# Ordering of the attention-output and softmax-denominator halves of PSUM banks 6 and 7 across PE, Activation and DVE

A Trainium2 kernel in raw Bass, reviewed for correctness before it was run.

## The reference

~~~python
import numpy as np
import jax
import jax.numpy as jnp
def _softmax(x, axis=-1):
    return jax.nn.softmax(x, axis=axis)
def _gelu(x):
    return jax.nn.gelu(x, approximate=True)
def _silu(x):
    return jax.nn.silu(x)
def _sigmoid(x):
    return jax.nn.sigmoid(x)
def _layernorm(x, axis=-1, eps=1e-05):
    m = jnp.mean(x, axis=axis, keepdims=True)
    v = jnp.var(x, axis=axis, keepdims=True)
    return (x - m) / jnp.sqrt(v + eps)
def _scatter_add(tgt, idx, src, axis=0):
    return tgt.at[idx].add(src)
def _segment_sum(src, seg, n):
    return jax.ops.segment_sum(src, seg, n)
kernel_name = 'mk_prb_d1_jaxref_r8_73d949'
def setup_inputs(seed: int=0):
    np.random.seed(seed)
    _w = jnp.asarray
    def _L0_attn_setup():
        import jax, jax.numpy as jnp
        import numpy as np
        from math import sqrt
        ROPE_BASE = 6000.0
        def _rope_tables(seq_len, rope_dim, dtype):
            inv_freq = 1.0 / ROPE_BASE ** (jnp.arange(0, rope_dim, 2, dtype=jnp.float32) / rope_dim)
            t = jnp.arange(seq_len, dtype=jnp.float32)
            freqs = jnp.outer(t, inv_freq)
            emb = jnp.concatenate([freqs, freqs], axis=-1)
            return (jnp.cos(emb).astype(dtype), jnp.sin(emb).astype(dtype))
        def _rotate_half(x):
            x1, x2 = jnp.split(x, 2, axis=-1)
            return jnp.concatenate([-x2, x1], axis=-1)
        key = jax.random.key(seed)
        k1, k2, k3 = jax.random.split(key, 3)
        B, S, D = (2, 256, 128)
        H, DK = (16, 64)
        x = jax.random.normal(k1, (B, S, D), dtype=jnp.float32)
        W_qkv = jax.random.normal(k2, (3, H, DK, D), dtype=jnp.float32) * 0.02
        W_o = jax.random.normal(k3, (D, H * DK), dtype=jnp.float32) * 0.02
        return {'x': x, 'W_qkv': W_qkv, 'W_o': W_o}
    _L0_attn_in = _L0_attn_setup()
    def _L0_ffn_setup():
        import jax, jax.numpy as jnp
        import numpy as np
        TOP_K = 2
        key = jax.random.key(seed)
        ks = jax.random.split(key, 5)
        B, T, D, F, E = (2, 256, 128, 512, 8)
        x = jax.random.normal(ks[0], (B, T, D), dtype=jnp.float32)
        router_w = jax.random.normal(ks[1], (D, E + 1), dtype=jnp.float32) * 0.02
        router_b = jax.random.normal(ks[2], (E + 1,), dtype=jnp.float32) * 0.02
        w1 = jax.random.normal(ks[3], (E, D, F), dtype=jnp.float32) * 0.02
        w2 = jax.random.normal(ks[4], (E, F, D), dtype=jnp.float32) * 0.02
        return {'x': x, 'router_w': router_w, 'router_b': router_b, 'w1': w1, 'w2': w2}
    _L0_ffn_in = _L0_ffn_setup()
    _d = {'L0_attn_x': _L0_attn_in['x'], 'L0_attn_W_qkv': _L0_attn_in['W_qkv'], 'L0_attn_W_o': _L0_attn_in['W_o'], 'L0_ffn_router_w': _L0_ffn_in['router_w'], 'L0_ffn_router_b': _L0_ffn_in['router_b'], 'L0_ffn_w1': _L0_ffn_in['w1'], 'L0_ffn_w2': _L0_ffn_in['w2']}
    _x0 = _d['L0_attn_x']
    _d['L0_attn_x'] = jax.random.normal(jax.random.fold_in(jax.random.key(seed), 1), (32, 256, 128), dtype=_x0.dtype)
    del _x0
    return _d
def reference(L0_attn_x, L0_attn_W_qkv, L0_attn_W_o, L0_ffn_router_w, L0_ffn_router_b, L0_ffn_w1, L0_ffn_w2):
    def _L0_attn_ref(x, W_qkv, W_o):
        import jax, jax.numpy as jnp
        import numpy as np
        from math import sqrt
        ROPE_BASE = 6000.0
        def _rope_tables(seq_len, rope_dim, dtype):
            inv_freq = 1.0 / ROPE_BASE ** (jnp.arange(0, rope_dim, 2, dtype=jnp.float32) / rope_dim)
            t = jnp.arange(seq_len, dtype=jnp.float32)
            freqs = jnp.outer(t, inv_freq)
            emb = jnp.concatenate([freqs, freqs], axis=-1)
            return (jnp.cos(emb).astype(dtype), jnp.sin(emb).astype(dtype))
        def _rotate_half(x):
            x1, x2 = jnp.split(x, 2, axis=-1)
            return jnp.concatenate([-x2, x1], axis=-1)
        B, S, D = x.shape
        _, H, DK, _ = W_qkv.shape
        rope_dim = DK // 2
        qkv = jnp.einsum('bsm,qhdm->bqhsd', x, W_qkv)
        cos, sin = _rope_tables(S, rope_dim, x.dtype)
        qk = qkv[:, :2, :, :, :rope_dim]
        qk_rot = qk * cos + _rotate_half(qk) * sin
        qkv = qkv.at[:, :2, :, :, :rope_dim].set(qk_rot)
        Q, K, V = (qkv[:, 0], qkv[:, 1], qkv[:, 2])
        scores = jnp.einsum('bhqd,bhkd->bhqk', Q, K)
        causal = jnp.triu(jnp.ones((S, S), dtype=bool), k=1)
        scores = jnp.where(causal, -jnp.inf, scores) / sqrt(DK)
        attn = jax.nn.softmax(scores, axis=-1)
        out = jnp.einsum('bhqk,bhkd->bhqd', attn, V)
        out = out.transpose(0, 2, 1, 3).reshape(B, S, H * DK)
        return jnp.einsum('bsh,dh->bsd', out, W_o)
    def _L0_ffn_ref(x, router_w, router_b, w1, w2):
        import jax, jax.numpy as jnp
        import numpy as np
        TOP_K = 2
        E = w1.shape[0]
        logits = x @ router_w + router_b
        probs = jax.nn.softmax(logits, axis=-1)
        top_v, top_i = jax.lax.top_k(probs, TOP_K)
        gates = jnp.sum(jax.nn.one_hot(top_i, E + 1, dtype=x.dtype) * top_v[..., None], axis=-2)
        h = jax.nn.gelu(jnp.einsum('btd,edf->ebtf', x, w1), approximate=False)
        y = jnp.einsum('ebtf,efd->ebtd', h, w2)
        out = jnp.einsum('bte,ebtd->btd', gates[..., :E], y) + gates[..., E:] * x
        return out
    x = L0_attn_x
    xn = _layernorm(x, axis=-1)
    x = x + _L0_attn_ref(xn, L0_attn_W_qkv, L0_attn_W_o) + _L0_ffn_ref(xn, L0_ffn_router_w, L0_ffn_router_b, L0_ffn_w1, L0_ffn_w2)
    return x
_drawn_inputs = setup_inputs
def setup_inputs(seed=0):
    import zlib
    import numpy as np
    out = dict(_drawn_inputs(seed))
    spreads = {}
    factors = {'L0_ffn_router_b': 4.64,
     'L0_ffn_w1': 5.693,
     'L0_ffn_w2': 5.602,
     'L0_attn_W_qkv': 2.808,
     'L0_attn_W_o': 2.831}
    for name, (base, spread) in spreads.items():
        noise = np.random.default_rng([zlib.crc32(name.encode()), seed]).standard_normal(out[name].shape)
        drawn = base * np.exp(spread * noise) if base else spread * noise
        out[name] = jnp.asarray(drawn.astype(out[name].dtype))
    for name, factor in factors.items():
        out[name] = (out[name] * factor).astype(out[name].dtype)
    return out
~~~

## The kernel before

This version failed with a data race:

~~~text
PsumBankConflict: PSUM bank conflict (core 0): Activation READ(bank7) and the earlier PE WRITE(bank7) both use PSUM bank 7, partitions 0-31, and nothing orders them: the earlier instruction is PE instruction #524 and engine Activation is only synchronized with PE instructions through #517. Two engines may not access one 2048-byte PSUM bank within the same 32-partition quadrant at the same time, reads included and whether or not their bytes overlap (here partitions 0-63 on PE and 0-127 on Activation): the bank is one single-ported RAM per partition and the hardware does not arbitrate. On trn2 the NEFF runs to completion and NRT reports TRAINIUM_NC_ERROR_TYPE_PSUM_COLLISION (NRT_EXEC_COMPLETED_WITH_ERR, code 1004), a colliding read can return corrupted data and a colliding Activation or DVE write is mostly dropped; measured for every pairing of a PE write, an Activation read or write and a DVE read or write in one block, clean across quadrants and across banks. Order the two with a semaphore wait, or put them on different banks. (neuron-cc's scheduler fences such pairs, in a pass concourse does not run; Tile serializes the accesses to each PSUM bank.)
Prior Instruction I-7248 :  PE Matmult out=[dt.float32@bank7_set+384:[[512, 64], [1, 128]]] in=[dt.float16@ident_h_set:[[128, 128], [1, 128]], dt.float16@inv_parts_set+29:[[32, 128], [0, 64]]] start_tensor_calc=False stop_tensor_calc=True tile_size=(128, 64) tile_position=(0, 0) 
[cut]
~~~

Parts that the change does not touch are left out, as marked.

~~~python
from contextlib import ExitStack
import concourse.bass as bass
from concourse import mybir
F32 = mybir.dt.float32
F16 = mybir.dt.float16
I16 = mybir.dt.int16
I32 = mybir.dt.int32
ALU = mybir.AluOpType
ACT = mybir.ActivationFunctionType
AX = mybir.AxisListType
P = 128
B, SEQ, D = 32, 256, 128
H, DK = 16, 64
ROPE = DK // 2
E, F = 8, 512
NT = B * SEQ // P
TPS = SEQ // P
GRP = 4
NG = H // GRP
FB = F // P
TOP = 2
MID = B // 2
PER = NT // MID
EARLY = 4
ET = 2 * P
MAX_T = NT * P // ET
TILES = TOP * NT * P // ET + E
SPARE = P
ROWS = SPARE + TILES * ET
BODY = 4
BITS = E.bit_length() - 1
BACKS = 4
LC = 16
NL = NT // LC
LQ = LC // 4
W_SCALE = 64.0
UNSCALE = 1.0 / W_SCALE
EPS = 1e-5
MASKED = 3.0e38
PW = P + 2 * P
PROLOGUE = [("rest", 0), ("rest", 1), ("rope", 0), ("rope", 1), ("rest", 2), ("rest", 3), ("rope", 2), ("rope", 3),
            ("v_low", 0), ("v_low", 1)]
BESIDE = [
# ... lines 44 to 48 left out
SEND_AT = [1, 3, 5, 7, 9, 11, 13, 15]
DISPATCH_AT = [0, 8]
GATHER_AT = [1, 3, 5, 7, 9, 9, 11, 13]
COMBINE_AT = [3, 5, 7, 9, 11, 12, 13, 15]
NEXT = ("rest", "rope", "v_low")
PJ_BANKS = 2
ROPES = 4
STACKED = 16
LO_HI = ((1, 0), (0, 1), (0, 0))
T_LAG, OUT_LAG, INV_LAG, PV_LAG, O_LAG, SCALE_LAG, SPLIT_LAG = 3, 4, 4, 5, 6, 7, 8
SUMS = 8
OPENING, FORMER, TURN, REOPEN, LATTER, FINAL = range(6)
FILLS = (OPENING, REOPEN)
# ... lines 62 to 69 left out
FULL = len(units_of(LATTER))
OPEN = len(PROLOGUE) + len(units_of(OPENING))
# ... lines 72 to 74 left out
def attention_and_experts(nc, x, wqk, wvo, rw, rb, experts, tables, sorted_x, sorted_y, out):
    with ExitStack() as ctx:
        def sb(name, shape, dt):
            return ctx.enter_context(nc.sbuf_tensor(name, shape, dt))
        def sem(name):
            return ctx.enter_context(nc.semaphore(name))
# ... lines 81 to 160 left out
        bank = [ctx.enter_context(nc.psum_tensor(f"bank{i}", [P, 512], F32)) for i in range(8)]
        PJ, SC, TP = bank[0:2], bank[2:4], bank[4:6]
        PV = [b[:, 0:SEQ] for b in bank[6:8]]
        INV = [b[:, SEQ:2 * SEQ] for b in bank[6:8]]
        LG = bank[6:8]
        XB, HB, YB = bank[0:2], bank[2:6], bank[6:8]
# ... lines 167 to 183 left out
        k_stacked = [sem(f"k_stacked{r}") for r in range(GRP)]
        s_ready, s_masked, exp_done, inv_done, t_ready, pv_done = (sem(n) for n in (
            "s_ready", "s_masked", "exp_done", "inv_done", "t_ready", "pv_done"))
        inv_hi, inv_ready, inv_turned = (sem(n) for n in ("inv_hi", "inv_ready", "inv_turned"))
        t_out = [sem("t_out_dve"), sem("t_out_act")]
        o_out, o_scaled, o_hi, o_done = sem("o_out"), sem("o_scaled"), sem("o_hi"), sem("o_done")
        y_done = sem("y_done")
        early_scaled, early_low = sem("early_scaled"), sem("early_low")
# ... lines 192 to 200 left out
        MADE = 7
        ZEROED = 3 + E + 1 + 3
# ... lines 203 to 208 left out
        WQK = [(4 * unit + c, head_rows(unit, c)) for unit in range(4) for c in range(4)]
# ... lines 210 to 249 left out
        def _(sp):
# ... lines 251 to 299 left out
            def store_former(b):
                u = b - MID
                sp.wait_ge(combined, TOP * PER * u + TOP * TPS)
                tiles_at = slice(TPS * u, TPS * u + TPS) if isinstance(u, int) else bass.ds(TPS * u, TPS)
                sp.dma_start(out_tiles[:, tiles_at, :], acc[:, tiles_at, :]).then_inc(stored, 16)
            def store_own(b):
                sp.wait_ge(y_done, TPS * b + TPS)
                tiles_at = slice(TPS * b, TPS * b + TPS) if isinstance(b, int) else bass.ds(TPS * b, TPS)
                sp.dma_start(out_tiles[:, tiles_at, :], acc[:, tiles_at, :]).then_inc(stored, 16)
            former_samples(sp, sample)
            def load(i, k):
                at = SPARE + i * ET
                sp.dma_start(xs[k], sorted_x[at:at + ET, :].rearrange("(k p) d -> p k d", p=P) if isinstance(i, int) else
                             sorted_x[bass.ds(at, ET), :].rearrange("(k p) d -> p k d", p=P)).then_inc(xs_in[k], 16)
            sp.wait_ge(sent, 16 * TOP * NT)
# ... lines 315 to 317 left out
            def body(n, last):
                for k in range(BODY):
# ... lines 320 to 324 left out
                    at = SPARE + i * ET
                    rows = sorted_y[at:at + ET, :] if isinstance(i, int) else sorted_y[bass.ds(at, ET), :]
                    sp.dma_start(rows.rearrange("(k p) d -> p k d", p=P), ys[k % 2]).then_inc(ys_out[k % 2], 16)
            with sp.Fori(0, TILES // BODY - 1) as n:
# ... lines 329 to 334 left out
        def _(pool):
# ... lines 336 to 366 left out
            def rope_add(j, m):
                if j >= 2:
                    pool.wait_ge(q_rope_lo, 2 * m + j - 1)
                elif not (isinstance(m, int) and m == 0):
                    pool.wait_ge(k_rope_lo, 2 * m + j - 1)
                pool.wait_ge(turn_done, ROPES * m + j + 1)
# ... lines 373 to 384 left out
            def o_split(J, j, parity):
                pool.wait_ge(o_scaled, J + 1)
                nc.gpsimd.tensor_tensor(pause[:], half[:, 0:1], half[:, 0:1], ALU.add)
                hi, lo = ot_hi[parity][:, j, :], ot_lo[parity][:, j, :]
# ... lines 389 to 403 left out
                    if sends:
                        i = SEND_AT.index(s)
                        if i % PER == 0:
                            pool.wait_ge(send_ready, 2 * b + i // PER + 1)
                        if not (at == OPENING and i == 0):
                            pool.wait_ge(sent, 16 * (PER * TOP * b + i))
                    if gathers:
                        u, k = b - MID, GATHER_AT.index(s)
                        if k == 0:
                            pool.wait_ge(rows_ready, u + 1)
                        if not (at == REOPEN and k < BACKS):
                            pool.wait_ge(combined, TOP * PER * u + k - BACKS + 1)
                    if not (at in FILLS and s < SPLIT_LAG) and (s - SPLIT_LAG) % 2 == 1:
                        o_split(8 * b + (s - SPLIT_LAG - 1) // 2, (s - SPLIT_LAG) % H // 2, parity if s >= SPLIT_LAG else 1 - parity)
                    for kind, j, u, psum, n in beside(b, at, s - 1):
                        if kind == "rope":
                            rope_add(j, b + 1)
                    if sends:
                        send(SEND_AT.index(s))
                    if gathers:
                        gather(GATHER_AT.index(s))
            def rest_of(b):
                for s in range(H, H + SPLIT_LAG):
                    if (s - SPLIT_LAG) % 2 == 1:
                        o_split(8 * b + (s - SPLIT_LAG - 1) // 2, (s - SPLIT_LAG) // 2, b % 2)
            former_samples(pool, sample)
            rest_of(MID - 1)
            for done in ys_out:
                pool.wait_ge(done, 16 * TILES // 2)
            latter_samples(pool, sample)
            rest_of(B - 1)
        @block.scalar
        def _(act):
            def raw(dst, src):
                nc.scalar.activation(dst, src, ACT.Copy, scale=W_SCALE).then_inc(raw_hi, 1)
            def square(i):
                act.wait_ge(mean_done, i + 1)
                for t in range(LC):
                    at = i * LC + t
                    last = nc.scalar.activation(xn[i % 2][:, t, :], acc[:, at, :], ACT.Square, bias=neg_mean[:, at:at + 1],
                                                accum_out=small[:, 2, at:at + 1])
                last.then_inc(squared, 1)
            def xT_high(i):
                for q in range(LQ):
                    n = i * LQ + q
                    act.wait_ge(xT_ready, n + 1)
                    nc.scalar.activation(xnT_hi[:, n * 512:(n + 1) * 512], bank[n % 4][:], ACT.Copy).then_inc(xT_hi, 1)
            for i in range(NL):
                square(i)
                if i >= 1:
                    xT_high(i - 1)
                if i == 1:
                    act.wait_ge(const_in, 96)
                    raw(rw_hi[:], rw_f[:])
                    act.wait_ge(wqk_in, 16)
                    for at, of in WQK:
                        last = nc.scalar.activation(by_head(wqk_hi[:, at, :]), of, ACT.Copy, scale=W_SCALE)
                    last.then_inc(raw_hi, 1)
                if i == 2:
                    act.wait_ge(wvo_in, 16)
                    raw(wvo_hi[:].rearrange("p k n -> p (k n)"), raw_vo)
            xT_high(NL - 1)
            def rest_high(j, u, psum, m, staged_before):
                if staged_before:
                    if j % 2 == 0:
                        for done in (q_stacked if j < 2 else k_stacked):
                            act.wait_ge(done, STACKED * m)
                act.wait_ge(pj_ready, u + 1)
                nc.scalar.activation(parts("rest", j)[0], both(psum), ACT.Copy,
                                     scale=-UNSCALE / 8 if j < 2 else UNSCALE).then_inc(rest_hi, 1)
            def rope_high(j, m):
                act.wait_ge(rope_sum, ROPES * m + j + 1)
                nc.scalar.activation(parts("rope", j)[0], roped[j % 2], ACT.Copy).then_inc(rope_hi, 1)
            def v_copy(kind, t, u, psum, done):
                if done is not None:
                    act.wait_ge(pv_done, done)
                act.wait_ge(pj_ready, u + 1)
                at = 0 if kind == "v_low" else 512
                nc.scalar.activation(v_sb[:, t, at:at + 512], psum[:], ACT.Copy, scale=UNSCALE).then_inc(v_ready, 1)
            for n, (kind, j) in enumerate(PROLOGUE):
                if kind == "rest":
                    rest_high(j, n, PJ[n % PJ_BANKS], 0, False)
                elif kind == "rope":
                    rope_high(j, 0)
                else:
                    v_copy(kind, j, n, PJ[n % PJ_BANKS], None)
            act.wait_ge(logits_done, 1)
            nc.scalar.activation(prob, logit, ACT.Exp).then_inc(exp_logits, 1)
            def split_high(e):
                act.wait_ge(raw_in[e], 16)
                nc.scalar.activation(w_hi[:, e, :, :], raw_e[e].rearrange("p (k f) -> p k f", k=2),
                                     ACT.Copy, scale=W_SCALE).then_inc(raw_hi, 1)
            for e in range(EARLY):
                split_high(e)
            def t_evict(G, s):
                act.wait_ge(t_ready, G + 1)
                if not (isinstance(G, int) and G < 4):
                    act.wait_ge(pv_done, G - 3)
                nc.scalar.activation(probsT[:, s % 4, :], TP[s % 2][:, 0:PW], ACT.Copy).then_inc(t_out[1], 1)
            def o_copy(J, j):
                act.wait_ge(pv_done, 2 * J + 2)
                if not (isinstance(J, int) and J < 2):
                    act.wait_ge(o_done, J - 1)
                nc.scalar.activation(o_whole[:, j % 2, :], PV[j % 2], ACT.Copy).then_inc(o_out, 1)
            def exps(b, s, at_first):
                G = 16 * b + s
                act.wait_ge(s_masked, G + 1)
                if not (at_first and s < 4):
                    act.wait_ge(t_ready, G - 3)
                if not (at_first and s < SUMS) and s % 2 == 0:
                    act.wait_ge(inv_done, 8 * b + (s - SUMS) // 2 + 1)
                for t, (at, w) in enumerate(((0, P), (P, 2 * P))):
                    last = nc.scalar.activation(probs[:, s % 4, at:at + w], masked[:, s % 4, at:at + w], ACT.Exp,
                                                bias=neg_max[:, s % 4, t:t + 1], scale=-1.0,
                                                accum_out=total[:, s % SUMS, t:t + 1])
                last.then_inc(exp_done, 1)
            def sample(b, parity, at):
                if at == OPENING:
                    act.wait_ge(early_low, EARLY)
                for s in range(H):
                    for kind, j, u, psum, n in beside(b, at, s - 1):
                        if kind == "rest":
                            rest_high(j, u, psum, b + 1, True)
                        elif kind in ("v_low", "v_high"):
                            v_copy(kind, j, u, psum, (16 * b + 8 if kind == "v_low" else None if at == OPENING else 16 * b))
                    if not (at in FILLS and s < O_LAG) and (s - O_LAG) % 2 == 1:
                        o_copy(8 * b + (s - O_LAG - 1) // 2, (s - O_LAG) % H // 2)
                    if not (at in FILLS and s < OUT_LAG) and (s - OUT_LAG) % 4 != 0:
                        t_evict(16 * b + s - OUT_LAG, (s - OUT_LAG) % 4)
                    for kind, j, u, psum, n in beside(b, at, s - 2):
                        if kind == "rope":
                            rope_high(j, b + 1)
                    exps(b, s, at == OPENING)
            def rest_of(b):
                t_evict(16 * b + 13, 1)
                o_copy(8 * b + 5, 5)
                t_evict(16 * b + 14, 2)
                t_evict(16 * b + 15, 3)
                o_copy(8 * b + 6, 6)
                o_copy(8 * b + 7, 7)
            former_samples(act, sample)
            act.wait_ge(s_ready, 8 * MID)
            for e in range(EARLY, E):
                split_high(e)
            rest_of(MID - 1)
            def xs_part(i, k):
                act.wait_ge(xs_ready, i + 1)
                if not (isinstance(i, int) and i < 2):
                    act.wait_ge(h_ready, 2 * i - 2)
                nc.scalar.activation(xs_hi[k % 2], XB[k % 2][:, 0:ET], ACT.Copy).then_inc(xs_high, 1)
            def output(i, k, first):
                act.wait_ge(y2_ready, i + 1)
                if not first:
                    act.wait_ge(ys_out[k % 2], 16 * (i // 2) if isinstance(i, int) else 8 * (i - k % 2))
                nc.scalar.activation(ys[k % 2].rearrange("p k d -> p (k d)"), YB[k % 2][:, 0:ET], ACT.Copy).then_inc(y2_done, 1)
            def body(n, first, last):
                for k in range(BODY):
                    i = BODY * n + k
                    if not (last and k == BODY - 1):
                        xs_part(i + 1, k + 1)
                    for j in range(2):
                        act.wait_ge(h_ready, 2 * i + j + 1)
                        if not (first and k < 2):
                            act.wait_ge(h_lo, 2 * i + j - 3)
                        nc.scalar.activation(hid[k % 2 * 2 + j], HB[k % 2 * 2 + j][:], ACT.Gelu, scale=UNSCALE).then_inc(h_gelu, 1)
                    act.wait_ge(h_gelu, 2 * i + 2)
                    if not (first and k < 2):
                        act.wait_ge(y2_ready, i - 1)
                    nc.scalar.activation(hid_hi[k % 2][:, 2:4, :].rearrange("p f t -> p (f t)"), hid[k % 2 * 2 + 1],
                                         ACT.Copy).then_inc(h_hi_act, 1)
                    if not (first and k == 0):
                        output(i - 1, (k - 1) % BODY, first and k <= 2)
            xs_part(0, 0)
            body(0, True, False)
            with act.Fori(1, TILES // BODY - 1) as n:
                body(n, False, False)
            body(TILES // BODY - 1, False, True)
            output(TILES - 1, BODY - 1, False)
            latter_samples(act, sample)
            rest_of(B - 1)
        @block.vector
        def _(dve):
            steps = [0]
            def step(ins):
                steps[0] += 1
                ins.then_inc(dv, 1)
                dve.wait_ge(dv, steps[0])
            def low(dst, src, hi, n):
                dve.wait_ge(raw_hi, n)
                return nc.vector.scalar_tensor_tensor(dst, src, W_SCALE, hi, ALU.mult, ALU.subtract)
            def xT_low(i):
                for q in range(LQ):
                    n = i * LQ + q
                    dve.wait_ge(xT_hi, n + 1)
                    nc.vector.tensor_tensor(xnT_lo[:, n * 512:(n + 1) * 512], bank[n % 4][:],
                                            xnT_hi[:, n * 512:(n + 1) * 512], ALU.subtract).then_inc(xT_done, 1)
            def means(i):
                ts = slice(i * LC, (i + 1) * LC)
                dve.wait_ge(x_in[i], 16)
                step(nc.vector.reduce_sum(small[:, 1, ts], acc[:, ts, :], axis=AX.X))
                nc.vector.tensor_scalar(neg_mean[:, ts], small[:, 1, ts], -1.0 / D, None, ALU.mult).then_inc(mean_done, 1)
# ... lines 605 to 712 left out
            def row(v, tile):
                return v[:, tile, :] if isinstance(tile, int) else v[:, bass.ds(tile, 1), :].rearrange("p a d -> p (a d)")
            def tile_slots(first, n):
                return slots[:, first:first + n, :] if isinstance(first, int) else slots[:, bass.ds(first, n), :]
            def dispatch(b, part):
                if not (isinstance(b, int) and b == 0):
                    dve.wait_ge(sent, 16 * PER * (TOP * b + part - 1))
                n = PER // 2
# ... lines 721 to 750 left out
            def turn(j, u, psum, m):
                rot = rot_q if j < 2 else rot_k
                cos, sin = (rot[:, f, :].unsqueeze(1).broadcast_to([P, 2, SEQ]) for f in range(2))
                dve.wait_ge(pj_ready, u + 1)
                if not (isinstance(m, int) and m == 0 and j == 0):
                    dve.wait_ge(rope_sum, ROPES * m + j)
                nc.vector.tensor_tensor(by_cos, both(psum), cos, ALU.mult)
# ... lines 758 to 799 left out
            def split_inverse(J, j):
                of = slice(2 * j % SUMS, 2 * j % SUMS + 2)
                inv, hi, lo = inv_total[:, of, :], inv_parts[:, 0, of, :], inv_parts[:, 1, of, :]
                dve.wait_ge(inv_done, J + 1)
                if not (isinstance(J, int) and J < SUMS // 2):
                    dve.wait_ge(inv_turned, J - SUMS // 2 + 1)
                nc.vector.tensor_scalar(hi, inv, W_SCALE, None, ALU.mult).then_inc(inv_hi, 1)
                dve.wait_ge(inv_hi, J + 1)
                nc.vector.scalar_tensor_tensor(lo, inv, W_SCALE, hi, ALU.mult, ALU.subtract).then_inc(inv_ready, 1)
            def t_evict(G, s):
                dve.wait_ge(t_ready, G + 1)
                if not (isinstance(G, int) and G < 4):
                    dve.wait_ge(pv_done, G - 3)
                nc.vector.tensor_copy(probsT[:, s % 4, :], TP[s % 2][:, 0:PW]).then_inc(t_out[0], 1)
            def o_scale(J, j):
                dve.wait_ge(o_out, J + 1)
                dve.wait_ge(inv_turned, J + 1)
                nc.vector.scalar_tensor_tensor(o_whole[:, j % 2, :], INV[j % 2], UNSCALE, o_whole[:, j % 2, :],
                                               ALU.mult, ALU.mult).then_inc(o_scaled, 1)
            def y_add(b, t, u, psum, former):
                if former:
# ... lines 821 to 829 left out
            def sample(b, parity, at):
                for s in range(H):
                    G = 16 * b + s
# ... lines 833 to 876 left out
            def xs_part(i, k):
                dve.wait_ge(xs_high, i + 1)
                if not (isinstance(i, int) and i < 2):
                    dve.wait_ge(h_ready, 2 * i - 2)
                nc.vector.tensor_tensor(xs_lo[k % 2], XB[k % 2][:, 0:ET], xs_hi[k % 2], ALU.subtract).then_inc(xs_done, 1)
# ... lines 882 to 884 left out
                    if j == 0 and not (first and k < 2):
                        dve.wait_ge(y2_ready, i - 1)
                    h = hid[k % 2 * 2 + j]
                    hi, lo = (v[k % 2][:, 2 * j:2 * j + 2, :].rearrange("p f t -> p (f t)") for v in (hid_hi, hid_lo))
                    if j == 0:
                        nc.vector.tensor_copy(hi, h).then_inc(h_hi, 1)
                        dve.wait_ge(h_hi, i + 1)
                    else:
                        dve.wait_ge(h_hi_act, i + 1)
                    nc.vector.tensor_tensor(lo, h, hi, ALU.subtract).then_inc(h_lo, 1)
            def body(n, first, last):
                for k in range(BODY):
                    i = BODY * n + k
                    if not (last and k == BODY - 1):
                        xs_part(i + 1, k + 1)
                    hidden_parts(i, k, first)
            xs_part(0, 0)
            body(0, True, False)
            with dve.Fori(1, TILES // BODY - 1) as n:
                body(n, False, False)
            body(TILES // BODY - 1, False, True)
            latter_samples(dve, sample)
            rest_of(B - 1, FINAL)
        @block.tensor
        def _(pe):
            mm = nc.tensor.matmul
            def split3(dst, a_hi, a_lo, b_hi, b_lo, start=True, stop=True):
                mm(dst, a_hi, b_lo, start=start, stop=False)
                mm(dst, a_lo, b_hi, start=False, stop=False)
                return mm(dst, a_hi, b_hi, start=False, stop=stop)
            pe.wait_ge(made, 3)
            def logits(i):
                pe.wait_ge(xT_done, (i + 1) * LQ)
                pe.wait_ge(split, 1)
                for t in range(i * LC, (i + 1) * LC):
                    at = t % (NT // 2) * (E + 1)
                    ts = slice(t * P, (t + 1) * P)
                    last = split3(LG[t // (NT // 2)][:, at:at + E + 1], xnT_hi[:, ts], xnT_lo[:, ts], rw_hi[:], rw_lo[:])
                return last
            for i in range(NL):
                pe.wait_ge(xn_done, i + 1)
                for q in range(LQ):
                    n = i * LQ + q
                    if n >= 4:
                        pe.wait_ge(xT_done, n - 3)
                    for t in range(4):
                        last = nc.tensor.transpose(bank[n % 4][:, t * P:(t + 1) * P], xn[i % 2][:, q * 4 + t, :], ident[:])
                    last.then_inc(xT_ready, 1)
                if i >= 1:
                    logits(i - 1)
            logits(NL - 1).then_inc(logits_ready, 1)
            def unit(kind, j, b, parity, dst, free):
                if free is not None:
                    pe.wait_ge(*free)
                if kind == "y":
                    pe.wait_ge(o_done, 8 * b + 8)
                    for g in range(8):
                        last = split3(dst[:, 0:D], ot_hi[parity][:, g, j * P:(j + 1) * P], ot_lo[parity][:, g, j * P:(j + 1) * P],
                                      wo_hi[:, g, :], wo_lo[:, g, :], start=(g == 0), stop=(g == 7))
                elif kind in ("v_low", "v_high"):
                    ts = bass.ds(b * SEQ + j * P, P)
                    at = 0 if kind == "v_low" else 512
                    last = split3(dst[:], xnT_hi[:, ts], xnT_lo[:, ts], wv_hi[:, at:at + 512], wv_lo[:, at:at + 512])
                else:
                    ts = bass.ds(b * SEQ, SEQ)
                    first_g = 4 * j + (0 if kind == "rope" else 2)
                    for i, g in enumerate((first_g, first_g + 1)):
                        last = split3(dst[:, i * SEQ:(i + 1) * SEQ], wqk_hi[:, g, :], wqk_lo[:, g, :],
                                      xnT_hi[:, ts], xnT_lo[:, ts])
                last.then_inc(pj_ready, 1)
            pe.wait_ge(split, 3)
            for n, (kind, j) in enumerate(PROLOGUE):
                unit(kind, j, 0, 0, PJ[n % PJ_BANKS], None if n < PJ_BANKS else read_out(*PROLOGUE[n - PJ_BANKS], 0))
            pe.wait_ge(made, MADE)
            pe.wait_ge(held_ready, 1)
            mm(bank[6][:, 0:E], below, held, start=True, stop=True)
            mm(bank[6][:, E:2 * E], ones, held, start=True, stop=True).then_inc(behind_ready, 1)
            def scores(b, s, parity, at_first):
                r, u = s // GRP, s // 2 % 2
                if s % GRP == 0:
                    pe.wait_ge(q_stacked[r], STACKED * b + STACKED)
                    pe.wait_ge(k_stacked[r], STACKED * b + STACKED)
                if not (at_first and s < 2):
                    pe.wait_ge(s_masked, 16 * b + s)
                for qs, at, w in ((slice(0, P), 0, P), (slice(P, SEQ), P, SEQ)):
                    for n, (ql, kl) in enumerate(LO_HI):
                        for h in range(2):
                            rows = slice(64 * h, 64 * h + 64)
                            last = mm(SC[h][:, at:at + w], q_stack[parity][rows, r, ql, u, qs], k_stack[parity][rows, r, kl, u, 0:w],
                                      start=(n == 0), stop=(n == 2))
                last.then_inc(s_ready, 1)
            def transposes(G, s, free):
                pe.wait_ge(exp_done, G + 1)
                if free is not None:
                    pe.wait_ge(*free)
                for k in range(3):
                    last = nc.tensor.transpose(TP[s % 2][:, k * P:(k + 1) * P], probs[:, s % 4, k * P:(k + 1) * P], ident[:])
                last.then_inc(t_ready, 1)
            def turn_sums(b, j):
                pe.wait_ge(inv_ready, 8 * b + j + 1)
                if not (isinstance(b, int) and b == 0 and j < 2):
                    pe.wait_ge(o_scaled, 8 * b + j - 1)
                for t in range(TPS):
                    for l in range(2):
                        for i in range(2):
                            of = inv_parts[:, l, 2 * j % SUMS + i, t:t + 1].broadcast_to([P, DK])
                            last = mm(INV[j % 2][64 * i:64 * i + 64, t * P:(t + 1) * P], of, ident_h[:], start=(l == 0), stop=(l == 1))
                last.then_inc(inv_turned, 1)
            def attend(b, j, at):
                if j % 4 == 0:
                    pe.wait_ge(v_ready, 4 * b + (2 if j == 0 else 4))
                if at == REOPEN and j == 0:
                    pe.wait_ge(y2_done, TILES)
                if not (at == OPENING and j < 2):
                    pe.wait_ge(o_out, 8 * b + j - 1)
                for i in range(2):
                    s = 2 * j + i
                    pe.wait_ge(*evicted(b, s))
                    rows = slice(64 * i, 64 * i + 64)
                    vs = slice(s * DK, (s + 1) * DK)
                    mm(PV[j % 2][rows, :], v_sb[:, 0, vs], probsT[:, s % 4, 0:SEQ], start=True, stop=False)
                    mm(PV[j % 2][rows, P:SEQ], v_sb[:, 1, vs], probsT[:, s % 4, SEQ:PW], start=False, stop=True).then_inc(pv_done, 1)
            def sample(b, parity, at):
                for s in range(H):
                    G = 16 * b + s
                    if s % 2 == 0:
                        scores(b, s, parity, at == OPENING)
                    ended = (b, s - PV_LAG) if s > PV_LAG else (b - 1, s - PV_LAG + H)
                    ends = ended[1] % 2 == 1 and not (at in FILLS and s <= PV_LAG)
                    if ends:
                        attend(ended[0], ended[1] // 2, at)
                        turn_sums(ended[0], ended[1] // 2)
                    for kind, j, u, psum, n in beside(b, at, s):
                        unit(kind, j, owner(kind, b), parity if kind == "v_high" else 1 - parity, psum, before(b, at, n))
                    if not (at in FILLS and s < T_LAG):
                        transposes(G - T_LAG, (s - T_LAG) % 4, None if at == OPENING and s < T_LAG + 2 else
                                   evicted(b, s - T_LAG - 2) if s >= T_LAG + 2 else evicted(b - 1, s - T_LAG - 2 + H))
            def rest_of(b, at):
                for s in range(H, H + PV_LAG):
                    if s < H + T_LAG:
                        transposes(16 * b + s - T_LAG, (s - T_LAG) % 4, evicted(b, s - T_LAG - 2))
                    if (s - PV_LAG) % 2 == 1:
                        attend(b, (s - PV_LAG) // 2, at)
                        turn_sums(b, (s - PV_LAG) // 2)
                for t in range(TPS):
                    n = len(units_of(at)) + t
                    unit("y", t, b, b % 2, PJ[n % PJ_BANKS], before(b, at, n))
            former_samples(pe, sample)
            rest_of(MID - 1, TURN)
            def tokens(i, k):
                if not (isinstance(i, int) and i < 2):
                    pe.wait_ge(xs_done, i - 1)
                pe.wait_ge(xs_in[k % BODY], 4 * (i - k % BODY) + 16)
                for j in range(ET // P):
                    last = nc.tensor.transpose(XB[k % 2][:, j * P:(j + 1) * P], xs[k % BODY][:, j, :], ident[:])
                last.then_inc(xs_ready, 1)
            def expert_weights(w, e, which, at):
                return w[:, bass.ds(e, 1), which, at].rearrange("p a n -> p (a n)")
            def hidden(e, k):
                for j in range(2):
                    for f in range(2):
                        fs = slice((2 * j + f) * P, (2 * j + f + 1) * P)
                        last = split3(HB[k % 2 * 2 + j][:, f * ET:(f + 1) * ET], expert_weights(w_hi, e, 0, fs),
                                      expert_weights(w_lo, e, 0, fs), xs_hi[k % 2], xs_lo[k % 2])
                    last.then_inc(h_ready, 1)
            def down(i, e, k, first):
                pe.wait_ge(h_lo, 2 * i + 2)
                if not first:
                    pe.wait_ge(y2_done, i - 1)
                for j in range(ET // P):
                    ts = slice(j * P, (j + 1) * P)
                    for fb in range(FB):
                        ds = slice(fb * D, (fb + 1) * D)
                        last = split3(YB[k % 2][:, ts], hid_hi[k % 2][:, fb, ts], hid_lo[k % 2][:, fb, ts],
                                      expert_weights(w_hi, e, 1, ds), expert_weights(w_lo, e, 1, ds),
                                      start=(fb == 0), stop=(fb == FB - 1))
                last.then_inc(y2_ready, 1)
            def two_bodies(n, first, last):
                words = body_experts[:].bitcast(I32)
                packed = pe.value_load(words[0:1, n:n + 1] if isinstance(n, int) else words[0:1, bass.ds(n, 1)],
                                       min_val=0, max_val=2 ** 31 - 1)
                for half in range(2):
                    e = [(packed >> (16 * half + BITS * k)) & (E - 1) for k in range(BODY + 1)]
                    for k in range(BODY):
                        i = 2 * BODY * n + half * BODY + k
                        start, end = first and half == 0, last and half == 1
                        pe.wait_ge(xs_done, i + 1)
                        if not (start and k < 2):
                            pe.wait_ge(h_gelu, 2 * i - 2)
                        if not (end and k == BODY - 1):
                            tokens(i + 1, k + 1)
                        hidden(e[k + 1], k)
                        if not (start and k == 0):
                            down(i - 1, e[k], k - 1, start and k <= 2)
                return e[BODY]
            pe.wait_ge(y_done, TPS * MID)
            pe.wait_ge(early_low, EARLY)
            pe.wait_ge(split, 3 + E - EARLY)
            tokens(0, 0)
            two_bodies(0, True, False)
            with pe.Fori(1, TILES // BODY // 2 - 1) as n:
                two_bodies(n, False, False)
            e = two_bodies(TILES // BODY // 2 - 1, False, True)
            down(TILES - 1, e, BODY - 1, False)
            latter_samples(pe, sample)
            rest_of(B - 1, FINAL)
def rotation_tables(np):
    inv = (1.0 / np.power(np.float32(6000.0), np.arange(0, ROPE, 2, dtype=np.float32) / np.float32(ROPE))).astype(np.float32)
    angle = np.outer(np.arange(SEQ, dtype=np.float32), inv).astype(np.float32)
    angle = np.concatenate([angle, angle], axis=1).T.astype(np.float64)
    sign = np.where(np.arange(ROPE) < ROPE // 2, -1.0, 1.0)[:, None]
    one = np.concatenate([np.cos(angle).astype(np.float32), (sign * np.sin(angle)).astype(np.float32)], axis=1)
    one = np.tile(one, (GRP, 1))
    return np.stack([one * np.float32(-UNSCALE / 8), one * np.float32(UNSCALE)]).astype(np.float32)
def kernel(**inputs):
# ... lines 1100 to 1125 left out
    args = [nc.dram_tensor(f"{n}_dram", a.shape, F32, kind="ExternalInput").ap() for n, a in arrays.items()]
    out = nc.dram_tensor("out_dram", (B, SEQ, D), F32, kind="ExternalOutput").ap()
    sorted_x, sorted_y = (nc.dram_tensor(n, (ROWS, D), F32, kind="Internal").ap() for n in ("sorted_x_dram", "sorted_y_dram"))
# ... lines 1129 to 1132 left out
~~~

## The change

Each of banks 6 and 7 holds a head pair's unnormalised attention output (`PV`, columns 0-255) and its reciprocal row sums turned along the free axis (`INV`, columns 256-511). The change makes every bank pass through one chain: PE writes both halves, Activation copies `PV` out, DVE multiplies by `INV`, and only then may PE start the pair two later. To do so, `o_copy` waits on `inv_turned`, and the wait on `o_scaled` moves from `turn_sums` to the head of `attend`, where it replaces the wait on `o_out`.

~~~diff
--- before.py
+++ after.py
@@ -500,9 +500,9 @@
                 if not (isinstance(G, int) and G < 4):
                     act.wait_ge(pv_done, G - 3)
                 nc.scalar.activation(probsT[:, s % 4, :], TP[s % 2][:, 0:PW], ACT.Copy).then_inc(t_out[1], 1)
             def o_copy(J, j):
-                act.wait_ge(pv_done, 2 * J + 2)
+                act.wait_ge(inv_turned, J + 1)
                 if not (isinstance(J, int) and J < 2):
                     act.wait_ge(o_done, J - 1)
                 nc.scalar.activation(o_whole[:, j % 2, :], PV[j % 2], ACT.Copy).then_inc(o_out, 1)
             def exps(b, s, at_first):
@@ -981,10 +981,8 @@
                     last = nc.tensor.transpose(TP[s % 2][:, k * P:(k + 1) * P], probs[:, s % 4, k * P:(k + 1) * P], ident[:])
                 last.then_inc(t_ready, 1)
             def turn_sums(b, j):
                 pe.wait_ge(inv_ready, 8 * b + j + 1)
-                if not (isinstance(b, int) and b == 0 and j < 2):
-                    pe.wait_ge(o_scaled, 8 * b + j - 1)
                 for t in range(TPS):
                     for l in range(2):
                         for i in range(2):
                             of = inv_parts[:, l, 2 * j % SUMS + i, t:t + 1].broadcast_to([P, DK])
@@ -995,9 +993,9 @@
                     pe.wait_ge(v_ready, 4 * b + (2 if j == 0 else 4))
                 if at == REOPEN and j == 0:
                     pe.wait_ge(y2_done, TILES)
                 if not (at == OPENING and j < 2):
-                    pe.wait_ge(o_out, 8 * b + j - 1)
+                    pe.wait_ge(o_scaled, 8 * b + j - 1)
                 for i in range(2):
                     s = 2 * j + i
                     pe.wait_ge(*evicted(b, s))
                     rows = slice(64 * i, 64 * i + 64)
~~~

## The check

The check is the build for the chip, then a run in the instruction-level simulator with its race detector on. The run must end, and the outputs must be finite and agree with the reference within bounds. The ways it can end:

A. it passes
B. a data race: two accesses to the same memory (SBUF, PSUM or DRAM) that nothing orders, a PSUM bank conflict among them
C. a semaphore race: a wait that different increments can meet, or an increment or clear that is not ordered with a wait and can change what the wait sees
D. deadlock or hang: instructions wait on each other for ever, whether the build finds the cycle, the simulator stops, or the run times out
E. NaN or inf turns up in an output or on the way
F. wrong values: finite, but they differ from the reference by more than the check allows
G. a read of memory that was never written or still holds another tile's data, or an access out of bounds
H. the build refuses the kernel: no space, an operand or instruction that the hardware rules do not allow, or a check of the builder such as low-precision accumulation
I. the chip stops the program with an error

## The review, before the run

**Banks 6 and 7, the reported fault.** Write J = 8b+j; a bank serves J and then J+2.
- PE runs `attend(J)` and then `turn_sums(J)` in program order. The last turning matmul carries `.then_inc(inv_turned, 1)`.
- Activation now reads after `act.wait_ge(inv_turned, J + 1)`, so it follows both PE writes. The old `pv_done` wait covered only the first.
- DVE reads `INV` after `o_out >= J+1`, so the two readers are ordered against each other. The Trainium skill's page "PSUM — Partial Sum Buffer" says read against read also collides.
- `attend(J+2)` waits `o_scaled >= 8b+(j+2)-1 = J+1`. That is DVE's read of J, which itself follows Activation's read of J.
- The wait deleted from `turn_sums` had the same value and now stands earlier on the same engine. Both guards skip only pairs 0 and 1 of sample 0.

No pair of accesses in the cycle is left open.

**Other users of these banks.**
- The logits and `behind` matmuls precede pairs 0 and 1. That code is unchanged, and the failed run went past it to pair 3 (`inv_parts_set+29` decodes to l=1, head slot 6, t=1).
- The expert phase starts after `pe.wait_ge(y_done, TPS * MID)`, which depends on `o_done`, hence on all former `o_scaled`.
- REOPEN waits `y2_done, TILES` before pair 0. Its `o_scaled` values 8·MID-1 and 8·MID are already met.

**Deadlock, Activation side.** `o_copy(J)` runs at Activation step 2j+7, and `turn_sums(J)` at PE step 2j+6. The next Activation operation is `t_evict` of head 2j+3. Its transposes come at PE step 2j+6, after `turn_sums(J)`, so Activation already had to wait past that point. `turn_sums(J)` itself needs `inv_ready`. By `INV_LAG` that is DVE step 2j+4, fed by exponentials of Activation steps 2j and 2j+1.

**Deadlock, PE side.** `attend(J+2)` is at PE step 2j+10. `scores` in that step has already waited `s_masked >= 16b+2j+10`, which is DVE's step 2j+9. By `SCALE_LAG`, `o_scale(J)` is at step 2j+8. DVE's eviction there needs at most `pv_done` 2J+1, from `attend(J)`, so nothing loops back.

**Tail.** `attend(5)`, `(6)` and `(7)` need `o_scale(3)`, `(4)` and `(5)`. Activation's order is `t_evict(13)`, `o_copy(5)`, `t_evict(14)`, `t_evict(15)`, `o_copy(6)`, `o_copy(7)`, which matches PE's order. DVE's `rest_of` is not shown. Even so, `o_scale(J)` already needed `inv_turned`, so what could break is an order that made an `o_scale(J)` wait for `attend(J+2)`, such as `o_scale(5)` for `attend(7)`.

**Semaphores.** `inv_turned` is raised only by PE and `o_scaled` only by DVE, once per pair. The new wait in `attend` uses the same register expression as before.

**Written bits.** `turn_sums` opens with `start=(l == 0)`, which clears the bank's bits while `PV` holds data. The same skill page says bits are cleared and data is kept. `PV`'s own accumulation is finished by then. The two values of `i` use partitions 0-63 and 64-127, so interleaving them does not clear a live group.

**SBUF reuse.**
- `o_whole`: `o_copy(J)` still waits `o_done >= J-1`, so the split of J-2 is finished.
- `inv_parts`: `split_inverse(J)` waits `inv_turned >= J-3`, so the turn of J-4 is done, for a ring of four pairs.
- `probsT`: eviction G waits `pv_done >= G-3`.

**Expert phase.** `XB`, `HB` and `YB` are guarded by `xs_done`, `h_gelu` and `y2_done` with a two-tile lag. They are untouched.

**Numerics.** `INV` is `of.T @ ident_h`, the reciprocals broadcast over 64 rows. The ×64 scale is undone by `UNSCALE`. Reciprocals are at most 1, so the fp16 high part is at most 64 and the low part restores precision.

**Least trust.** The DVE sample order and its `rest_of` are cut. Everything after pair 3 of sample 0 was also not reached by the failed run, so a later conflict or value error is possible.

Chances: A 80%, B 6%, C 1%, D 4%, E 1%, F 6%, G 1%, H 0.5%, I 0.5%.

Forecast: A.

## The result

The version deadlocked.

~~~text
DeadlockException: Deadlock detected!
simulate(): machine quiescent with 32 timeline(s) still parked — deadlock:
  core 0 I-1072: parked on SemWait { wait: SyncWait { sync_type: semaphore, id: 167, ant_name: Some("o_scaled"), wait_mode: sem_ge_imm, wait_value: Some(132), wait_reg: None }, receive_overhead_ns: 35 }
  core 0 I-1073: parked on DeviceAcquire { device: Engine { engine: Pool, component: WAIT_STAGE }, role: OTHER, parts: DeviceParts { mask: 65535, mode: 0 } }
  core 0 I-1075: parked on DeviceAcquire { device: Engine { engine: Pool, component: WAIT_STAGE }, role: OTHER, parts: DeviceParts { mask: 65535, mode: 0 } }
  core 0 I-1077: parked on DeviceAcquire { device: Engine { engine: Pool, component: WAIT_STAGE }, role: OTHER, parts: DeviceParts { mask: 65535, mode: 0 } }
  core 0 I-12868: parked on DeviceAcquire { device: Engine { engine: PE, component: WAIT_STAGE }, role: OTHER, parts: DeviceParts { mask: 65535, mode: 0 } }
  core 0 I-12868: parked on SemWait { wait: SyncWait { sync_type: semaphore, id: 156, ant_name: Some("s_masked"), wait_mode: sem_ge_imm, wait_value: Some(270), wait_reg: None }, receive_overhead_ns: 29 }
  core 0 I-12869: parked on DeviceAcquire { device: Engine { engine: PE, component: WAIT_STAGE }, role: OTHER, parts: DeviceParts { mask: 65535, mode: 0 } }
  core 0 I-12870: parked on DeviceAcquire { device: Engine { engine: PE, component: WAIT_STAGE }, role: OTHER, parts: DeviceParts { mask: 65535, mode: 0 } }
  core 0 I-12871: parked on DeviceAcquire { device: Engine { engine: PE, component: WAIT_STAGE }, role: OTHER, parts: DeviceParts { mask: 65535, mode: 0 } }
  core 0 I-12872: parked on DeviceAcquire { device: Engine { engine: PE, component: WAIT_STAGE }, role: OTHER, parts: DeviceParts { mask: 65535, mode: 0 } }
  core 0 I-12873: parked on DeviceAcquire { device: Engine { engine: PE, component: WAIT_STAGE }, role: OTHER, parts: DeviceParts { mask: 65535, mode: 0 } }
  core 0 I-12874: parked on DeviceAcquire { device: Engine { engine: PE, component: WAIT_STAGE }, role: OTHER, parts: DeviceParts { mask: 65535, mode: 0 } }
  core 0 I-12875: parked on DeviceAcquire { device: Engine { engine: PE, component: WAIT_STAGE }, role: OTHER, parts: DeviceParts { mask: 65535, mode: 0 } }
  core 0 I-12882: parked on DeviceAcquire { device: Engine { engine: PE, component: WAIT_STAGE }, role: OTHER, parts: Devi
~~~

## The repair

A later version passed the same check. Against the failing version:

~~~diff
--- before.py
+++ after.py
@@ -394,40 +394,40 @@
                     out=sorted_x, out_offset=bass.IndirectOffsetOnAxis(ap=rows_at[:, i:i + 1], axis=0),
                     in_=stage[:, i // TOP, :], in_offset=None).then_inc(sent, 16)
             def gather(k):
                 nc.gpsimd.indirect_dma_start(
                     out=stage[:, k % BACKS, :], out_offset=None, in_=sorted_y[0:ROWS, :],
                     in_offset=bass.IndirectOffsetOnAxis(ap=rows_at[:, k:k + 1], axis=0)).then_inc(gathered[k % BACKS], 16)
             def sample(b, parity, at):
                 for s in range(H):
                     sends = at in (OPENING, FORMER, TURN) and s in SEND_AT
-                    gathers = at in (REOPEN, LATTER, FINAL) and s in GATHER_AT
+                    gathers = [k for k, step in enumerate(GATHER_AT) if step == s] if at in (REOPEN, LATTER, FINAL) else []
                     if sends:
                         i = SEND_AT.index(s)
                         if i % PER == 0:
                             pool.wait_ge(send_ready, 2 * b + i // PER + 1)
                         if not (at == OPENING and i == 0):
                             pool.wait_ge(sent, 16 * (PER * TOP * b + i))
-                    if gathers:
-                        u, k = b - MID, GATHER_AT.index(s)
+                    for k in gathers:
+                        u = b - MID
                         if k == 0:
                             pool.wait_ge(rows_ready, u + 1)
                         if not (at == REOPEN and k < BACKS):
                             pool.wait_ge(combined, TOP * PER * u + k - BACKS + 1)
                     if not (at in FILLS and s < SPLIT_LAG) and (s - SPLIT_LAG) % 2 == 1:
                         o_split(8 * b + (s - SPLIT_LAG - 1) // 2, (s - SPLIT_LAG) % H // 2, parity if s >= SPLIT_LAG else 1 - parity)
                     for kind, j, u, psum, n in beside(b, at, s - 1):
                         if kind == "rope":
                             rope_add(j, b + 1)
                     if sends:
                         send(SEND_AT.index(s))
-                    if gathers:
-                        gather(GATHER_AT.index(s))
+                    for k in gathers:
+                        gather(k)
             def rest_of(b):
                 for s in range(H, H + SPLIT_LAG):
                     if (s - SPLIT_LAG) % 2 == 1:
                         o_split(8 * b + (s - SPLIT_LAG - 1) // 2, (s - SPLIT_LAG) // 2, b % 2)
             former_samples(pool, sample)
             rest_of(MID - 1)
             for done in ys_out:
                 pool.wait_ge(done, 16 * TILES // 2)
             latter_samples(pool, sample)
~~~

## Which parts matter

Each of these was run through the same check:

- only the part of the repair at lines 403 to 403 (from `gathers = at in (REOPEN, LATTER, FINAL) and s in GATHER_AT`) of the failing version: deadlocked, as before
- the repair without its part at lines 410 to 411 (from `if gathers:`) of the failing version: passed the check
- the repair without its part at lines 423 to 424 (from `if gathers:`) of the failing version: deadlocked, as before

## Why

**Cause.** The fault is in Pool's gather schedule, which the change does not touch. `GATHER_AT = [1, 3, 5, 7, 9, 9, 11, 13]` has eight entries, one per gather, and step 9 stands in it twice. Pool's `sample` tests `s in GATHER_AT` and then calls `gather(GATHER_AT.index(s))`. `index(9)` always returns 4, and the loop meets `s = 9` once per sample. The gathers issued are therefore k = 0, 1, 2, 3, 4, 6, 7, and gather 5 is never issued.

**Count.** `NT` is 64, `MID` is 16, so `PER` is 4 and a latter sample has `TOP * PER` = 8 gathers. `COMBINE_AT = [3, 5, 7, 9, 11, 12, 13, 15]` schedules eight combines, the sixth (k = 5) at step 12. With `BACKS = 4`, k = 5 uses slot 1 and `gathered[1]`, which gets one completion in the sample instead of two. DVE's combine code and DVE's own parked line are cut, so its wait on that second completion is inferred.

**How the message arises.** This is a missing increment, not a cycle. The parked values place it in sample 16, the first latter sample:
- PE waits `s_masked` 270 = 16·16 + 14, which is `scores` at step 14. It had passed step 12's wait for 268. DVE therefore finished the masking of step 11 and not that of step 13.
- Pool waits `o_scaled` 132. `o_split` waits J + 1, so J = 131 = 8·16 + 3, which Pool reaches at step 15. By `SCALE_LAG`, DVE scales that pair at step 14.

In code order both things waited for lie after DVE's step 12. On this reading DVE is the holder, stopped between the masking of step 11 and that of step 13; Pool and PE wait for it. Pool's later gathers 6 and 7 did not stop it: they need `combined` 3 and 4, which combines 0 to 3 supply by step 9.

**The change.** The version before has the same gather lines, but stopped first on the bank conflict at PE instruction #524. This version ran on into sample 16. The repair keeps the new waits on `inv_turned` and `o_scaled` and passes, so those lines are not the cause.

**The repair.** The new `gathers` list holds every k whose step is `s`. The final loop, `for k in gathers:` with `gather(k)`, issues each of them, so step 9 issues 4 and 5. The runs of parts decide:
- The list alone deadlocked, since `gather(GATHER_AT.index(s))` still issues one gather.
- Without the loop at lines 423 to 424, it deadlocked.
- Without the loop over the waits at lines 410 to 411, it passed.

The list and the issuing loop together are the cure. They supply the missing transfer and do not merely drop a wait.

The loop over waits gives gather 5 its own wait, `combined` at least 8u + 2, before slot 1 is filled again; it is not needed to pass. A likely reason is that Pool's `o_split` at step 9 already waits `o_scaled` 8b + 1. DVE raises that at step 8, after combine 1 at step 5. DVE's code there is cut, so this is not settled.

## On a chip

It would hang a chip as well: if DVE waits, as inferred, for the completion of a DMA that no instruction issues, no timing can satisfy it. This rests on the code and on the Trainium skill's page "Debugging Trainium Hangs", which names an unsatisfiable set of semaphore waits as a cause of kernel hangs.

## The review in hindsight

The review's reasoning about banks 6 and 7 fits the results: no conflict was reported up to sample 16, and the repaired kernel keeps those waits.

Its count of semaphores was right but too narrow: "`inv_turned` is raised only by PE and `o_scaled` only by DVE, once per pair." The review did not count the gathers against the combines; it names neither `gathered` nor `combined`. Yet it also wrote "Everything after pair 3 of sample 0 was also not reached by the failed run, so a later conflict or value error is possible." That is the reason to count the unreached phases as closely as the changed lines. It named a conflict or a wrong value there, not a hang, and gave D 4%.

The combine code was left out, but the fault could be seen without it. `GATHER_AT` was printed with 9 twice, and `GATHER_AT.index(s)` in Pool's `sample`. `pool.wait_ge(combined, TOP * PER * u + k - BACKS + 1)` shows eight combines per sample. Walking `s` from 0 to 15 gives seven gathers against those eight, with k = 5 absent.

## What to carry to other kernels

When a schedule is a list of steps, and code turns a step into an item with `in` and `.index()`, look for repeated steps: each repeat silently drops an item. Count the items issued over one whole trip against the items consumed. After a fix to a kernel that stopped early, count the phases the failed run never reached as well, because an unchanged fault there can become the next failure.
